# A change to a kernel

A Trainium2 kernel in raw Bass. Each change is traced through the code before it is run; then its result is given, and at the end why.

## The inputs

From the reference program:

~~~python
kernel_name = 'mk_decoder_preln_d1_seqx_r8_6cd3f8'
~~~

The reference program's inputs, by name, type and shape:

~~~text
x: float32 [8, 128, 256]
ctx_2048: float32 [8, 128, 256]
L0_attn_Wq: float32 [256, 256]
L0_attn_bq: float32 [256]
L0_attn_Wk: float32 [256, 64]
L0_attn_bk: float32 [64]
L0_attn_Wv: float32 [256, 64]
L0_attn_bv: float32 [64]
L0_attn_Wo: float32 [256, 256]
L0_attn_bo: float32 [256]
L0_ffn_gate_w: float32 [16, 256]
L0_ffn_sgate_w: float32 [1, 256]
L0_ffn_w13: float32 [16, 352, 256]
L0_ffn_w2: float32 [16, 256, 176]
L0_ffn_shared_gate_up_w: float32 [1408, 256]
L0_ffn_shared_down_w: float32 [256, 704]
~~~

## The kernel

This version passes the check below. Parts that the changes do not touch are left out, as marked.

~~~python
from contextlib import ExitStack
import numpy as np
import concourse.bass as bass
from concourse import mybir
F32 = mybir.dt.float32
F32R = mybir.dt.float32r
BF16 = mybir.dt.bfloat16
U32 = mybir.dt.uint32
U16 = mybir.dt.uint16
ALU = mybir.AluOpType
ACT = mybir.ActivationFunctionType
AX = mybir.AxisListType
B, T, D = 8, 128, 256
NH, DH, NG = 16, 16, 4
# ... lines 15 to 20 stand in the diff
TOPK = 4
NE, HE, HS = 16, 176, 704
HID = NE * HE + HS
NC = -(-HID // 128)
RING = 4
PARTS = 3
NCO = NE + 1
HALF = 512
NHALF = B * T // HALF
HB = B // NHALF
WROW = KC * 256 + D
SCALE = DH ** -0.5
EPS = 1e-5
MASKED = -1e30
WARM = (11, 2, 10, 3)
def decoder_layer(nc, x_in, ctx_in, wqkv_in, bqkv_in, wo_in, bo_in, rope_in, masks_in, gate_in,
                  chunks_in, select_in, ident_in, iota_in, out):
    ctx = ExitStack()
    with ctx:
        def sb(name, shape, dt=F32):
            return ctx.enter_context(nc.sbuf_tensor(name, shape, dt))
        def bank(name, dt=F32):
            return ctx.enter_context(nc.psum_tensor(name, [128, 2048 // mybir.dt.size(dt)], dt))
        def sem(name):
            return ctx.enter_context(nc.semaphore(name))
        ident = sb("ident", [128, 128])
# ... lines 47 to 51 left out
        wo = sb("wo", [128, KC, D])
        bo = sb("bo", [128, D])
        gate = sb("gate", [128, KC, NCO + 1])
        gate_h = sb("gate_h", [128, KC, NCO + 1], F32R)
        gate_l = sb("gate_l", [128, KC, NCO + 1], F32R)
# ... lines 57 to 70 stand in the diff
        xt1 = sb("xt1", [128, KC, 128])
# ... lines 72 to 86 stand in the diff
        values_t = sb("values_t", [128, BLK, 128])
        inv = sb("inv", [128, NH])
        attn = sb("attn", [128, D])
        attn_t = sb("attn_t", [128, KC, 128])
        values_tc = sb("values_tc", [128, BLK, 128])
# ... lines 92 to 94 left out
        mv2 = sb("mv2", [128, 2, 2])
        ve2 = sb("ve2", [128, 2])
        rstd2 = sb("rstd2", [128, 2])
# ... lines 98 to 120 left out
        gu = sb("gu", [128, 2, HALF])
        hid = sb("hid", [128, 2, HALF])
# ... lines 123 to 129 stand in the diff
        ps_g, ps_u, ps_c, ps_y, ps_t = [pb[0], pb[1]], [pb[2], pb[3]], pb[4], [pb[5], pb[6]], pb[7]
        x_first = sem("x_first")
# ... lines 132 to 140 left out
        pads_ready = sem("pads_ready")
# ... lines 142 to 146 left out
        rstd1_ready = sem("rstd1_ready")
# ... lines 148 to 152 left out
        qkv_psum = sem("qkv_psum")
        qkv_ready = sem("qkv_ready")
# ... lines 155 to 161 stand in the diff
        max_ready = [sem("max_ready_s"), sem("max_ready_c")]
        probs_ready = [sem("probs_ready_s"), sem("probs_ready_c")]
        probs_t_psum = [sem("probs_t_psum_s"), sem("probs_t_psum_c")]
        probs_t_ready = [[sem("probs_t_ready_s0"), sem("probs_t_ready_s1")],
                         [sem("probs_t_ready_c0"), sem("probs_t_ready_c1")]]
        values_psum = [sem("values_psum_s"), sem("values_psum_c")]
        values_taken = [sem("values_taken_s"), sem("values_taken_c")]
# ... lines 169 to 172 left out
        attn_t_ready = sem("attn_t_ready")
        wo_psum = sem("wo_psum")
        x2_ready = sem("x2_ready")
        stat_ready = [sem("stat_ready_s"), sem("stat_ready_c")]
        mv_ready = [sem("mv_ready_s"), sem("mv_ready_c")]
# ... lines 178 to 184 stand in the diff
        qtc_ready = sem("qtc_ready")
        x3_ready = sem("x3_ready")
# ... lines 187 to 213 left out
        y_stored = sem("y_stored")
        block = ctx.enter_context(nc.Block())
        SELF, CROSS = 0, 1
        def store(sp, half, pair):
# ... lines 218 to 224 stand in the diff
            sp.dma_start(wqkv[:, :, :], wqkv_in.rearrange("(k p) n -> p k n", p=128)).then_inc(wqkv_loaded, 16)
            sp.dma_start(rope[:, :, :], rope_in).then_inc(rope_loaded, 16)
            sp.dma_start(x[:, 2:B, :], x_in[2:B].rearrange("b p d -> p b d")).then_inc(x_rest, 16)
            sp.dma_start(ctx_sb[:, :, :], ctx_in.rearrange("b p d -> p b d")).then_inc(ctx_loaded, 16)
            sp.dma_start(gate[:, :, :], gate_in.rearrange("(k p) n -> p k n", p=128)).then_inc(gate_loaded, 16)
            sp.dma_start(iota[:, :], iota_in.partition_broadcast(128)).then_inc(gate_loaded, 16)
            def load_chunk(n, c, r):
                if not isinstance(n, int) or n >= RING:
                    sp.wait_ge(wl_ready, n - RING + 1)
                    sp.wait_ge(co_psum, n - RING + 1)
                sp.dma_start(w_raw[:, r, :], chunks_in[bass.ds(c, 1)].rearrange("c p n -> p (c n)")).then_inc(w_loaded[r], 16)
                sp.dma_start(sel[:, r, :].bitcast(U16), select_in[bass.ds(c, 1)].rearrange("c p n -> p (c n)")).then_inc(w_loaded[r], 16)
# ... lines 237 to 242 left out
            for half in range(NHALF):
                for pair in range(2):
                    store(sp, half, pair)
            sp.wait_ge(y_stored, 16 * NHALF * 2)
# ... lines 247 to 262 stand in the diff
            pool.tensor_copy(ident_b[:, :], ident[:, :]).then_inc(ident_b_ready, 1)
            pool.wait_ge(var1_ready, 2)
            pool.tensor_tensor(rstd1[:, 2:B], ve1[:, 2:B], expo[:, 2:B], ALU.pow).then_inc(rstd1_ready, 1)
# ... lines 266 to 268 left out
            for b in range(B):
                ins = pool.tensor_tensor(x2[:, b, :], x[:, b, :], bo[:, :], ALU.add)
            ins.then_inc(xb_ready, 1)
            pool.wait_ge(ctx_loaded, 16)
            def inverse_deviation(kind, b):
                pool.wait_ge(ve_ready[kind], b + 1)
                pool.tensor_tensor(rstd2[:, kind:kind + 1], ve2[:, kind:kind + 1], expo[:, 0:1], ALU.pow
                                   ).then_inc(rstd_ready[kind], 1)
            def pad_context(c):
                if not isinstance(c, int) or c:
                    pool.wait_ge(values_psum[CROSS], 2 * c)
# ... lines 280 to 290 stand in the diff
            with pool.Fori(2, B) as t:
                iteration(t, True, True)
# ... lines 293 to 307 left out
        def _(act):
            act.dma_start(ident[:, :], ident_in).then_inc(ident_loaded, 16)
            act.dma_start(bqkv[:, :], bqkv_in.partition_broadcast(128)).then_inc(rope_loaded, 16)
            act.dma_start(masks[:, :, :].bitcast(U16), masks_in).then_inc(masks_loaded, 16)
            act.dma_start(bo[:, :], bo_in.partition_broadcast(128)).then_inc(wo_loaded, 16)
            act.dma_start(wo[:, :, :], wo_in.rearrange("(k p) n -> p k n", p=128)).then_inc(wo_loaded, 16)
            def front_a(f):
# ... lines 315 to 328 stand in the diff
                    for j in range(BLK):
                        ins = act.activation(probs[:, g, j, :], ps_s[g][:, 128 * j:128 * j + 128], ACT.Exp,
                                             bias=neg_max[:, g, j:j + 1])
                    ins.then_inc(probs_ready[kind], 1)
            def take_probs_t(kind, b, g):
# ... lines 334 to 343 stand in the diff
                               ).then_inc(attn_t_ready, 1)
            def take_xth(b, source):
                act.wait_ge(xt3_psum, b + 1)
                act.activation(xth[:, :, bass.ds(b * T, T)],
                               source[:, 0:KC * 128].rearrange("p (k n) -> p k n", k=KC), ACT.Copy
# ... lines 349 to 353 left out
            def route_exps(half):
# ... lines 355 to 357 left out
                act.activation(ex_g[:, bs], logits[:, bs, NE], ACT.Exp, scale=-1.0).then_inc(exps_ready, 1)
            def take_coefs(half):
                act.wait_ge(coef_psum, half + 1)
                act.activation(coef_t[:, half * HALF:(half + 1) * HALF], ps_w[0:PARTS * NCO, :].bitcast(BF16)[:, 0:HALF],
# ... lines 362 to 385 stand in the diff
                iteration(t, True, True)
            def high_part(n, r, m):
                act.wait_ge(w_loaded[r], 32 * (m + 1))
                if not isinstance(n, int) or n >= RING:
# ... lines 390 to 398 stand in the diff
            route_exps(0)
# ... lines 400 to 406 stand in the diff
                    r = (k + 2) % RING
                    high_part(n + 2, r, q + (k + 2) // RING)
                act.wait_ge(up_psum, 2 * n + 1)
                if not isinstance(n, int) or n >= 2:
# ... lines 411 to 415 left out
                act.activation(hid_h[:, k % 2, :], hid[:, k % 2, :], ACT.Copy).then_inc(hidh_ready, 1)
# ... lines 417 to 442 left out
        def _(dve):
            def one(ap, i):
                return ap[:, bass.ds(i, 1), :].rearrange("p b d -> p (b d)")
# ... lines 446 to 450 left out
            def first_norms(bs):
# ... lines 452 to 458 left out
                dve.tensor_scalar(ve1[:, bs], mv1[:, bs, 1], EPS, None, ALU.add).then_inc(var1_ready, 1)
            def front_n(f):
                dve.wait_ge(xt1_psum, f)
                dve.tensor_scalar(xn1[:, :], one(x, f), mv1[:, bass.ds(f, 1), 0], rstd1[:, bass.ds(f, 1)], ALU.subtract, ALU.mult).then_inc(xn1_ready, 1)
            def front_r(f):
                dve.wait_ge(qkv_psum, f + 1)
                dve.tensor_tensor(qkv[:, :], ps_w[:, 0:QKV], bqkv[:, :], ALU.add).then_inc(qkv_ready, 1)
                dve.wait_ge(qkv_ready, f + 1)
                halves = qkv[:, 0:ROT].rearrange("p (h s i) -> p h s i", s=2, i=DH // 2)
                sines = rope[:, 1, :].rearrange("p (h s i) -> p h s i", s=2, i=DH // 2)
                turn = swapped[:, :].rearrange("p (h s i) -> p h s i", s=2, i=DH // 2)
                dve.tensor_tensor(turned[:, :], qkv[:, 0:ROT], rope[:, 0, :], ALU.mult).then_inc(rope_step, 1)
# ... lines 471 to 493 stand in the diff
                    dve.tensor_reduce(neg_max[:, g, :], ps_s[g].rearrange("p (j n) -> p j n", j=BLK), AX.X, ALU.max,
                                      negate=True).then_inc(max_ready[kind], 1)
            def take_probs_t(kind, b, g):
# ... lines 497 to 506 stand in the diff
                dve.reciprocal(inverse[:, :], heads[:, :, DH]).then_inc(inv_ready[kind], 1)
                dve.wait_ge(inv_ready[kind], b + 1)
                if kind == SELF:
                    heads = heads.rearrange("p (j g) c -> p j g c", j=BLK)
                    dve.tensor_tensor(result[:, :].rearrange("p (g j d) -> p j g d", g=NG, j=BLK), heads[:, :, :, 0:DH],
                                      inverse[:, :].rearrange("p (j g) -> p j g", j=BLK).unsqueeze(3).broadcast_to([128, BLK, NG, DH]),
                                      ALU.mult).then_inc(attn_ready[kind], 1)
# ... lines 514 to 519 left out
            def statistics(kind, b):
                rows, rows_ready = ((x2, x2_ready), (x3, x3_ready))[kind]
                dve.wait_ge(rows_ready, b + 1)
                carry_wait(2 * kind)
                dve.bn_stats(stat2[:, kind, :], one(rows, b)).then_inc(stat_ready[kind], 1)
                dve.wait_ge(stat_ready[kind], b + 1)
                carry_wait(2 * kind + 1)
                dve.bn_aggr(mv2[:, kind, :], stat2[:, kind, :]).then_inc(mv_ready[kind], 1)
# ... lines 528 to 530 left out
            def cross_rows(b):
                normalise(CROSS, b, inv_c, attn_c)
                dve.wait_ge(attn_ready[CROSS], b + 1)
                dve.tensor_tensor(one(x3, b), attn_c[:, :], one(x2, b), ALU.add).then_inc(x3_ready, 1)
            def third_norm(b):
# ... lines 536 to 574 stand in the diff
                if cross_on:
                    take_probs_t(CROSS, t - 1, 0)
                front_k(t + 1)
                if cross_on:
                    take_probs_t(CROSS, t - 1, 1)
                front_v(t + 1)
                if cross_on:
                    take_probs_t(CROSS, t - 1, 3)
                dve.wait_ge(wo_psum, t + 1)
                if isinstance(t, int):
# ... lines 585 to 597 stand in the diff
            dve.wait_ge(rope_loaded, 32)
            front_r(0)
# ... lines 600 to 607 stand in the diff
            dve.tensor_tensor(gate_l[:, :, :], gate[:, :, :], gate_h[:, :, :].bitcast(F32), ALU.subtract
# ... lines 609 to 651 left out
            def route_sum(half):
# ... lines 653 to 655 left out
                link(dve.tensor_tensor(coef[:, bs, 0:NE], picked[:, 0, bs, :], over(ex_inv[:, bs], NE), ALU.mult))
            def route_parts(half):
                bs = slice(half * HB, (half + 1) * HB)
                link(dve.tensor_copy(coef_b[:, bs, 0, :], coef[:, bs, :]))
                link(dve.tensor_tensor(coef_r[:, 0, bs, :], coef[:, bs, :], coef_b[:, bs, 0, :], ALU.subtract))
# ... lines 661 to 668 stand in the diff
            row_max(CROSS, B - 1, 0)
            take_xtl(B - 2, ps_x)
            row_max(CROSS, B - 1, 1)
# ... lines 672 to 680 left out
            def chunk(n, k):
                dve.wait_ge(silu_ready, n + 1)
                dve.wait_ge(up_psum, 2 * n + 2)
                dve.tensor_tensor(gu[:, k % 2, :], silu[:, k % 2, :], ps_u[k % 2][:, :], ALU.mult).then_inc(gu_ready, 1)
# ... lines 685 to 688 left out
                dve.tensor_tensor(hid[:, k % 2, :], gu[:, k % 2, :], ps_c[:, :], ALU.mult).then_inc(hid_ready, 1)
# ... lines 690 to 694 left out
                dve.tensor_copy(y_t[:, 1, :], ps_y[1][:, :]).then_inc(yt_ready, 1)
# ... lines 696 to 702 stand in the diff
                if k == 0:
                    take_xtl(B - 1, ps_w)
# ... lines 705 to 724 left out
        def _(pe):
            def front_a(f):
# ... lines 727 to 729 left out
                for k in range(KC):
                    ins = pe.transpose(ps_w[:, 128 * k:128 * k + 128], xn1[:, 128 * k:128 * k + 128], ident[:, :])
                ins.then_inc(xt1_psum, 1)
            def front_b(f):
                pe.wait_ge(xt1_ready, f + 1)
# ... lines 735 to 758 stand in the diff
            def transpose_probs(kind, b, u):
                for g in (2 * u, 2 * u + 1):
                    pe.wait_ge(probs_ready[kind], 4 * b + g + 1)
                    for j in range(BLK):
                        ins = pe.transpose(ps_s[g][:, 128 * j:128 * j + 128], probs[:, g, j, :], ident[:, :])
                    ins.then_inc(probs_t_psum[kind], 1)
            def values(kind, b, u):
                pe.wait_ge(probs_t_ready[kind][u], 2 * b + 2)
                if kind == SELF:
                    pe.wait_ge(v_ready, b + 1)
                for g in (2 * u, 2 * u + 1):
                    out_rows = slice(PAD * g, PAD * g + PAD)
                    if kind == SELF:
                        ins = pe.matmul(ps_o[out_rows, :], v_pad[:, g, :],
                                        probs_t[:, g, :, :].rearrange("p j n -> p (j n)"), start=True, stop=True)
                        continue
                    for j in range(BLK):
                        ins = pe.matmul(ps_o[out_rows, 128 * j:128 * j + 128], c_pad[:, j, g, :], probs_t[:, g, j, :],
                                        start=True, stop=True)
                ins.then_inc(values_psum[kind], 1)
            def turn_values(kind, b):
                pe.wait_ge(values_taken[kind], b + 1)
                for j in range(BLK):
                    ins = pe.transpose(ps_o[:, 128 * j:128 * j + 128], (values_t if kind == SELF else values_tc)[:, j, :],
                                       ident[:, :])
                ins.then_inc(rows_psum[kind], 1)
            def turn_attn(b):
                pe.wait_ge(attn_ready[SELF], b + 1)
                for k in range(KC):
                    ins = pe.transpose(ps_x[:, 128 * k:128 * k + 128], attn[:, 128 * k:128 * k + 128], ident[:, :])
                ins.then_inc(attn_t_psum, 1)
            def project(b):
                pe.wait_ge(attn_t_ready, b + 1)
                pe.wait_ge(kt_ready, b + 2)
# ... lines 793 to 811 stand in the diff
                for k in range(KC):
                    ins = pe.transpose(target[:, 128 * k:128 * k + 128], xn3[:, 128 * k:128 * k + 128], ident[:, :])
# ... lines 814 to 841 stand in the diff
                    scores(CROSS, c, 1)
# ... lines 843 to 857 stand in the diff
            def three(outs, pairs_h, pairs_l, first, last):
# ... lines 859 to 862 left out
                for i, (w, m) in enumerate(todo):
                    ins = pe.matmul(outs, w, m, start=first and i == 0, stop=last and i == len(todo) - 1,
# ... lines 865 to 873 left out
            def turn_logits(half):
                pe.wait_ge(lt_ready, half + 1)
                for i in range(HB):
                    b = half * HB + i
                    ins = pe.transpose(ps_w[:, (NCO + 1) * i:(NCO + 1) * (i + 1)], logits_t[:, T * b:T * b + T],
                                       ident[0:NCO + 1, 0:NCO + 1])
                ins.then_inc(logits_psum, 1)
            def turn_coefs(half):
                pe.wait_ge(coef_ready, half + 1)
                for i in range(HB):
                    ins = pe.transpose(ps_w[0:PARTS * NCO, :].bitcast(BF16)[:, T * i:T * i + T],
                                       coef_b[:, half * HB + i, :, :].rearrange("p s e -> p (s e)"), ident_b[:, :])
                ins.then_inc(coef_psum, 1)
            def keep_clock(n):
                for _ in range(n):
                    pe.matmul(ps_s[0], zero_b[:, 0:128], zero_b[:, :], start=True, stop=True)
# ... lines 890 to 902 stand in the diff
            pe.wait_ge(wo_loaded, 32)
# ... lines 904 to 906 left out
                iteration(t, True, True)
# ... lines 908 to 919 stand in the diff
            transpose_probs(CROSS, B - 1, 1)
# ... lines 921 to 1009 left out
            for pair in range(2):
                turn_rows(NHALF - 1, pair)
def bf16_bits(table):
    return (table.astype(np.float32).view(np.uint32) >> 16).astype(np.uint16)
def lay_out(inputs):
# ... lines 1015 to 1022 stand in the diff
    freq = (1.0 / f(10000.0) ** (np.arange(half, dtype=f) * f(2.0) / f(DH))).astype(f)
    angle = (np.arange(T, dtype=f)[:, None] * freq[None, :]).astype(f)
    cos, sin = np.cos(angle).astype(f), np.sin(angle).astype(f)
    heads = ROT // DH
    got["rope_in"] = np.stack([np.tile(np.concatenate([cos, cos], 1), (1, heads)),
                               np.tile(np.concatenate([-sin, sin], 1), (1, heads))], axis=1).astype(f)
    i, j = np.arange(T)[:, None], np.arange(T)[None, :]
    seen = [(i >= j) & ((j >= i - 64) | (j < 4)), i >= j]
    got["masks_in"] = np.stack([np.tile(np.where(s, 0.0, MASKED), (1, BLK)) for s in seen], axis=1)
# ... lines 1032 to 1042 left out
    one = (owner.reshape(NC, 1, 128) == np.arange(NCO)[None, :, None])
# ... lines 1044 to 1058 left out
~~~

## The check

Each version is built for the chip and then run in the instruction-level simulator with its race detector on. The run must end, and the outputs must be finite and agree with the reference within bounds. A version can fail by a data race, a semaphore race, a deadlock, NaN or inf, wrong values, a read of memory that it has not written, or a refusal by the build. The simulator fills memory that was never written with NaN and refuses most reads of bytes that still belong to an earlier tile. The race detector takes semaphore waits and drains, with what follows from them, as order. Queue order serves between TensorE's matmuls and transposes, except in the row-tile case below; on another engine it does not order a compute instruction's write after an earlier compute instruction's read, whatever the distance. It also counts as data races, when nothing orders them, two engines on one PSUM bank and 32-partition quadrant, reads included; two matmuls from different row tiles of one tiling mode into one bank and quadrant; and two Pool instructions in which different Q7 cores both read or both write the same 16 partitions, the cores being counted from each operand's start partition. A wait on an engine's compute instruction covers its earlier compute instructions. Most reads of SBUF or PSUM bytes last written under another tensor's name are refused, padding included.

## Change 1, to the kernel above

~~~diff
--- before.py
+++ after.py
@@ -15,6 +15,7 @@
 PAD = 32
 BLK = 4
 ROWT = 4
+STK = 64
 KC = D // 128
 QKV = NH * DH + 2 * NG * DH
 ROT = NH * DH + NG * DH
@@ -57,14 +58,14 @@
         iota = sb("iota", [128, NE])
         expo = sb("expo", [128, B])
         zero_b = sb("zero_b", [128, HALF], BF16)
-        x = sb("x", [128, B + 1, D])
+        x = sb("x", [128, B + 2, D])
         ctx_sb = sb("ctx_sb", [128, B, D])
         x2 = sb("x2", [128, B, D])
         x3 = sb("x3", [128, B, D])
         stat1 = sb("stat1", [128, B, 6])
-        mv1 = sb("mv1", [128, B + 1, 2])
+        mv1 = sb("mv1", [128, B + 2, 2])
         ve1 = sb("ve1", [128, B])
-        rstd1 = sb("rstd1", [128, B + 1])
+        rstd1 = sb("rstd1", [128, B + 2])
         xth = sb("xth", [128, KC, B * T], F32R)
         xtl = sb("xtl", [128, KC, B * T], F32R)
         xn1 = sb("xn1", [128, D])
@@ -72,15 +73,19 @@
         qkv = sb("qkv", [128, QKV])
         turned = sb("turned", [128, ROT])
         swapped = sb("swapped", [128, ROT])
-        q_pad = sb("q_pad", [128, BLK, ROWT, PAD])
-        k_pad = sb("k_pad", [128, NG, PAD])
+        qk = sb("qk", [128, ROT])
+        q_stk = sb("q_stk", [128, NH, STK], F32R)
+        k_stk = sb("k_stk", [128, NG, STK], F32R)
         v_pad = sb("v_pad", [128, NG, PAD])
-        qt = sb("qt", [128, BLK, 128])
-        kt = sb("kt", [128, 128])
-        qc_pad = sb("qc_pad", [128, BLK, ROWT, PAD])
+        qt = sb("qt", [128, 2, BLK, 128], F32R)
+        kt = sb("kt", [128, 2, 128], F32R)
+        xn2 = sb("xn2", [128, D])
+        qc_stk = sb("qc_stk", [128, NH, STK], F32R)
+        ctx_rows = sb("ctx_rows", [128, D])
+        c_stk = sb("c_stk", [128, NH, STK], F32R)
         c_pad = sb("c_pad", [128, BLK, ROWT, PAD])
-        qtc = sb("qtc", [128, BLK, 128])
-        ktc = sb("ktc", [128, BLK, 128])
+        qtc = sb("qtc", [128, 2, BLK, 128], F32R)
+        ktc = sb("ktc", [128, 2, BLK, 128], F32R)
         neg_max = sb("neg_max", [128, ROWT, BLK])
         probs = sb("probs", [128, ROWT, BLK, 128])
         probs_t = sb("probs_t", [128, ROWT, BLK, 128])
@@ -123,7 +128,6 @@
         hid_h = sb("hid_h", [128, 2, HALF], F32R)
         hid_l = sb("hid_l", [128, 2, HALF], F32R)
         y_t = sb("y_t", [128, KC, HALF])
-        y = sb("y", [128, NHALF * 2, 2, D])
         pb = [bank(f"bank{i}") for i in range(8)]
         ps_s = [pb[g][:, :] for g in range(ROWT)]
         ps_x, ps_q, ps_o, ps_w = pb[4], pb[5], pb[6], pb[7]
@@ -155,7 +159,10 @@
         rope_step = sem("rope_step")
         v_ready = sem("v_ready")
         qk_ready = sem("qk_ready")
-        qkt_psum = sem("qkt_psum")
+        qk_high = sem("qk_high")
+        qk_low = sem("qk_low")
+        q_psum = sem("q_psum")
+        k_psum = sem("k_psum")
         qt_ready = sem("qt_ready")
         kt_ready = sem("kt_ready")
         scores_psum = [sem("scores_psum_s"), sem("scores_psum_c")]
@@ -178,7 +185,12 @@
         ve_ready = [sem("ve_ready_s"), sem("ve_ready_c")]
         rstd_ready = [sem("rstd_ready_s"), sem("rstd_ready_c")]
         xn2_ready = sem("xn2_ready")
+        xn2_high = sem("xn2_high")
+        xn2_low = sem("xn2_low")
         c_pad_ready = sem("c_pad_ready")
+        ctx_rows_ready = sem("ctx_rows_ready")
+        ctx_high = sem("ctx_high")
+        ctx_low = sem("ctx_low")
         ct_psum = sem("ct_psum")
         ktc_ready = sem("ktc_ready")
         qc_psum = sem("qc_psum")
@@ -218,7 +230,7 @@
             m = 2 * half + pair
             sp.wait_ge(y_ready, m + 1)
             b = m * 2
-            sp.dma_start(out[b:b + 2].rearrange("b p d -> p b d"), y[:, m, :, :]).then_inc(y_stored, 16)
+            sp.dma_start(out[b:b + 2].rearrange("b p d -> p b d"), x3[:, b:b + 2, :]).then_inc(y_stored, 16)
         @block.sync
         def _(sp):
             sp.dma_start(x[:, 0:2, :], x_in[0:2].rearrange("b p d -> p b d")).then_inc(x_first, 16)
@@ -247,16 +259,17 @@
         @block.gpsimd
         def _(pool):
             pool.memset(zero_b[:, :], 0.0).then_inc(zeros_ready, 1)
-            pool.memset(q_pad[:, :, :, :], 0.0).then_inc(pads_ready, 1)
-            pool.memset(k_pad[:, :, :], 0.0).then_inc(pads_ready, 1)
+            pool.memset(q_stk[:, :, :].bitcast(F32), 0.0).then_inc(pads_ready, 1)
+            pool.memset(k_stk[:, :, :].bitcast(F32), 0.0).then_inc(pads_ready, 1)
             pool.memset(v_pad[:, :, :], 1.0).then_inc(pads_ready, 1)
             pool.memset(expo[:, :], -0.5).then_inc(pads_ready, 1)
-            pool.memset(rstd1[:, B:B + 1], 0.0).then_inc(pads_ready, 1)
-            pool.memset(mv1[:, B:B + 1, :], 0.0).then_inc(pads_ready, 1)
-            pool.memset(qc_pad[:, :, :, :], 0.0).then_inc(pads_ready, 1)
+            pool.memset(rstd1[:, B:B + 2], 0.0).then_inc(pads_ready, 1)
+            pool.memset(mv1[:, B:B + 2, :], 0.0).then_inc(pads_ready, 1)
+            pool.memset(qc_stk[:, :, :].bitcast(F32), 0.0).then_inc(pads_ready, 1)
+            pool.memset(c_stk[:, :, :].bitcast(F32), 0.0).then_inc(pads_ready, 1)
             pool.memset(c_pad[:, :, :, :], 1.0).then_inc(pads_ready, 1)
-            pool.memset(x[:, B, :], 0.0).then_inc(pads_ready, 1)
-            pool.wait_ge(pads_ready, 9)
+            pool.memset(x[:, B:B + 2, :], 0.0).then_inc(pads_ready, 1)
+            pool.wait_ge(pads_ready, 10)
             pool.wait_ge(var1_ready, 1)
             pool.tensor_tensor(rstd1[:, 0:2], ve1[:, 0:2], expo[:, 0:2], ALU.pow).then_inc(rstd1_ready, 1)
             pool.wait_ge(ident_loaded, 16)
@@ -280,11 +293,26 @@
                 pool.tensor_copy(c_pad[:, :, :, 0:DH],
                                  ctx_sb[:, bass.ds(c, 1), :].rearrange("p b (j g d) -> p (b j) g d", j=BLK, g=ROWT)
                                  ).then_inc(c_pad_ready, 1)
+            def stack_context(c):
+                first = isinstance(c, int) and c == 0
+                source = ctx_sb[:, bass.ds(c, 1), :]
+                parts = c_stk[:, :, :].rearrange("p h (s d) -> p h s d", d=DH)
+                if not first:
+                    pool.wait_ge(ct_psum, 2 * c)
+                    pool.wait_ge(ctx_low, c)
+                pool.tensor_copy(parts[:, :, 0:3:2, :], source.rearrange("p b (h d) -> p (b h) d", h=NH)
+                                 .unsqueeze(2).broadcast_to([128, NH, 2, DH])).then_inc(ctx_high, 1)
+                pool.tensor_copy(ctx_rows[:, :], source.rearrange("p b d -> p (b d)")).then_inc(ctx_rows_ready, 1)
+                pool.wait_ge(ctx_high, c + 1)
+                pool.wait_ge(ctx_rows_ready, c + 1)
+                pool.tensor_tensor(parts[:, :, 1, :], ctx_rows[:, :].rearrange("p (h d) -> p h d", h=NH),
+                                   parts[:, :, 0, :].bitcast(F32), ALU.subtract).then_inc(ctx_low, 1)
             def iteration(t, cross_on, tail_on):
                 if cross_on:
                     pad_context(t - 1)
                 if tail_on:
                     inverse_deviation(CROSS, t - 2)
+                stack_context(t)
                 inverse_deviation(SELF, t)
             iteration(0, False, False)
             iteration(1, True, False)
@@ -315,14 +343,18 @@
                 act.wait_ge(xt1_psum, f + 1)
                 act.activation(xt1[:, :, :], ps_w[:, 0:KC * 128].rearrange("p (k n) -> p k n", k=KC), ACT.Copy
                                ).then_inc(xt1_ready, 1)
-            def front_c(f):
-                act.wait_ge(qkt_psum, f + 1)
-                act.activation(qt[:, :, :], ps_q[:, :].rearrange("p (j n) -> p j n", j=BLK), ACT.Copy, scale=SCALE
+            def front_c(f, u):
+                act.wait_ge(q_psum, 2 * f + u + 1)
+                act.activation(qt[:, u, :, :], ps_q[:, :].rearrange("p (j n) -> p j n", j=BLK), ACT.Copy, scale=SCALE
                                ).then_inc(qt_ready, 1)
-            def cross_q(c):
-                act.wait_ge(qc_psum, c + 1)
-                act.activation(qtc[:, :, :], ps_q[:, :].rearrange("p (j n) -> p j n", j=BLK), ACT.Copy, scale=SCALE
+            def cross_q(c, u):
+                act.wait_ge(qc_psum, 2 * c + u + 1)
+                act.activation(qtc[:, u, :, :], ps_q[:, :].rearrange("p (j n) -> p j n", j=BLK), ACT.Copy, scale=SCALE
                                ).then_inc(qtc_ready, 1)
+            def cross_k(c, u):
+                act.wait_ge(ct_psum, 2 * c + u + 1)
+                act.activation(ktc[:, u, :, :], ps_x[:, :].rearrange("p (j n) -> p j n", j=BLK), ACT.Copy
+                               ).then_inc(ktc_ready, 1)
             def exps(kind, b, u):
                 for g in (2 * u, 2 * u + 1):
                     act.wait_ge(max_ready[kind], 4 * b + g + 1)
@@ -334,10 +366,10 @@
                 act.wait_ge(probs_t_psum[kind], 4 * b + g + 1)
                 act.activation(probs_t[:, g, :, :], ps_s[g].rearrange("p (j n) -> p j n", j=BLK), ACT.Copy
                                ).then_inc(probs_t_ready[kind][g // 2], 1)
-            def take_values(b):
-                act.wait_ge(values_psum[CROSS], 2 * b + 2)
-                act.activation(values_tc[:, :, :], ps_o[:, :].rearrange("p (j n) -> p j n", j=BLK), ACT.Copy
-                               ).then_inc(values_taken[CROSS], 1)
+            def take_values(kind, b):
+                act.wait_ge(values_psum[kind], 2 * b + 2)
+                act.activation((values_t if kind == SELF else values_tc)[:, :, :],
+                               ps_o[:, :].rearrange("p (j n) -> p j n", j=BLK), ACT.Copy).then_inc(values_taken[kind], 1)
             def take_attn_t(b):
                 act.wait_ge(attn_t_psum, b + 1)
                 act.activation(attn_t[:, :, :], ps_x[:, 0:KC * 128].rearrange("p (k n) -> p k n", k=KC), ACT.Copy
@@ -362,24 +394,31 @@
                                ACT.Copy).then_inc(coef_t_ready, 1)
             def iteration(t, cross_on, tail_on):
                 if tail_on:
-                    take_values(t - 2)
+                    take_values(CROSS, t - 2)
                 exps(SELF, t, 0)
                 front_a(t + 1)
+                if cross_on:
+                    cross_k(t - 1, 0)
+                    cross_q(t - 1, 0)
                 exps(SELF, t, 1)
                 if cross_on:
-                    cross_q(t - 1)
+                    cross_k(t - 1, 1)
+                    cross_q(t - 1, 1)
                 take_probs_t(SELF, t, 2)
+                take_values(SELF, t)
                 if tail_on:
                     take_xth(t - 2, ps_x)
                 if cross_on:
                     exps(CROSS, t - 1, 0)
                     exps(CROSS, t - 1, 1)
                 take_attn_t(t)
+                front_c(t + 1, 0)
                 if cross_on:
                     take_probs_t(CROSS, t - 1, 2)
-                front_c(t + 1)
+                front_c(t + 1, 1)
             front_a(0)
-            front_c(0)
+            front_c(0, 0)
+            front_c(0, 1)
             iteration(0, False, False)
             iteration(1, True, False)
             with act.Fori(2, B) as t:
@@ -390,9 +429,11 @@
                     act.wait_ge(down_done, n - RING + 1)
                 act.activation(w_h[:, r, :], w_raw[:, r, :], ACT.Copy).then_inc(wh_ready, 1)
             high_part(0, 0, 0)
-            take_values(B - 2)
+            take_values(CROSS, B - 2)
             take_logits_t(0)
-            cross_q(B - 1)
+            for u in range(2):
+                cross_k(B - 1, u)
+                cross_q(B - 1, u)
             high_part(1, 1, 0)
             take_xth(B - 2, ps_x)
             exps(CROSS, B - 1, 0)
@@ -400,7 +441,7 @@
             exps(CROSS, B - 1, 1)
             take_probs_t(CROSS, B - 1, 1)
             take_probs_t(CROSS, B - 1, 2)
-            take_values(B - 1)
+            take_values(CROSS, B - 1)
             take_coefs(0)
             def chunk(n, k, q, ahead=True):
                 if ahead:
@@ -471,23 +512,31 @@
                 dve.tensor_tensor(turn[:, :, 0, :], halves[:, :, 1, :], sines[:, :, 0, :], ALU.mult).then_inc(rope_step, 1)
                 dve.tensor_tensor(turn[:, :, 1, :], halves[:, :, 0, :], sines[:, :, 1, :], ALU.mult).then_inc(rope_step, 1)
             def front_p(f):
+                nq = NH * DH
                 dve.wait_ge(rope_step, 3 * (f + 1))
-                nq = NH * DH
-                dve.tensor_tensor(q_pad[:, :, :, 0:DH].rearrange("p j g d -> p g j d"),
-                                  turned[:, 0:nq].rearrange("p (g j d) -> p g j d", g=NG, j=BLK),
-                                  swapped[:, 0:nq].rearrange("p (g j d) -> p g j d", g=NG, j=BLK), ALU.add
-                                  ).then_inc(qk_ready, 1)
-                dve.tensor_tensor(k_pad[:, :, 0:DH],
-                                  turned[:, nq:ROT].rearrange("p (g d) -> p g d", g=NG),
-                                  swapped[:, nq:ROT].rearrange("p (g d) -> p g d", g=NG), ALU.add).then_inc(qk_ready, 1)
+                dve.tensor_tensor(qk[:, :], turned[:, :], swapped[:, :], ALU.add).then_inc(qk_ready, 1)
+                queries = qk[:, 0:nq].rearrange("p (h d) -> p h d", h=NH)
+                keys = qk[:, nq:ROT].rearrange("p (h d) -> p h d", h=NG)
+                q_parts = q_stk[:, :, :].rearrange("p h (s d) -> p h s d", d=DH)
+                k_parts = k_stk[:, :, :].rearrange("p h (s d) -> p h s d", d=DH)
+                dve.wait_ge(qk_ready, f + 1)
+                dve.tensor_copy(q_parts[:, :, 0:2, :], queries.unsqueeze(2).broadcast_to([128, NH, 2, DH])
+                                ).then_inc(qk_high, 1)
+                dve.tensor_copy(k_parts[:, :, 0:3:2, :], keys.unsqueeze(2).broadcast_to([128, NG, 2, DH])
+                                ).then_inc(qk_high, 1)
+                dve.wait_ge(qk_high, 2 * f + 2)
+                dve.tensor_tensor(q_parts[:, :, 2, :], queries, q_parts[:, :, 0, :].bitcast(F32), ALU.subtract
+                                  ).then_inc(qk_low, 1)
+                dve.tensor_tensor(k_parts[:, :, 1, :], keys, k_parts[:, :, 0, :].bitcast(F32), ALU.subtract
+                                  ).then_inc(qk_low, 1)
             def front_v(f):
                 if not isinstance(f, int) or f:
                     dve.wait_ge(values_psum[SELF], 2 * f)
                 dve.tensor_copy(v_pad[:, :, 0:DH], qkv[:, ROT:QKV].rearrange("p (g d) -> p g d", g=NG)
                                 ).then_inc(v_ready, 1)
             def front_k(f):
-                dve.wait_ge(qkt_psum, f + 1)
-                dve.tensor_copy(kt[:, :], ps_w[:, 0:128]).then_inc(kt_ready, 1)
+                dve.wait_ge(k_psum, f + 1)
+                dve.tensor_copy(kt[:, :, :], ps_w[:, 0:256].rearrange("p (u n) -> p u n", u=2)).then_inc(kt_ready, 1)
             def row_max(kind, b, u):
                 for g in (2 * u, 2 * u + 1):
                     dve.wait_ge(scores_psum[kind], 4 * b + g + 1)
@@ -497,10 +546,6 @@
                 dve.wait_ge(probs_t_psum[kind], 4 * b + g + 1)
                 dve.tensor_copy(probs_t[:, g, :, :], ps_s[g].rearrange("p (j n) -> p j n", j=BLK)
                                 ).then_inc(probs_t_ready[kind][g // 2], 1)
-            def take_values(b):
-                dve.wait_ge(values_psum[SELF], 2 * b + 2)
-                dve.tensor_copy(values_t[:, :, :], ps_o[:, :].rearrange("p (j n) -> p j n", j=BLK)
-                                ).then_inc(values_taken[SELF], 1)
             def normalise(kind, b, inverse, result):
                 dve.wait_ge(rows_psum[kind], b + 1)
                 heads = ps_o[:, :].rearrange("p (h c) -> p h c", h=NH)
@@ -536,39 +581,49 @@
                 dve.wait_ge(rstd_ready[CROSS], b + 1)
                 dve.tensor_scalar(xn3[:, :], one(x3, b), mv2[:, CROSS, 0:1], rstd2[:, CROSS:CROSS + 1],
                                   ALU.subtract, ALU.mult).then_inc(xn3_ready, 1)
+            def second_norm(b):
+                dve.wait_ge(rstd_ready[SELF], b + 1)
+                dve.tensor_scalar(xn2[:, :], one(x2, b), mv2[:, SELF, 0:1], rstd2[:, SELF:SELF + 1],
+                                  ALU.subtract, ALU.mult).then_inc(xn2_ready, 1)
+            def stack_queries(b):
+                queries = xn2[:, :].rearrange("p (h d) -> p h d", h=NH)
+                parts = qc_stk[:, :, :].rearrange("p h (s d) -> p h s d", d=DH)
+                dve.wait_ge(xn2_ready, b + 1)
+                dve.tensor_copy(parts[:, :, 0:2, :], queries.unsqueeze(2).broadcast_to([128, NH, 2, DH])
+                                ).then_inc(xn2_high, 1)
+                dve.wait_ge(xn2_high, b + 1)
+                dve.tensor_tensor(parts[:, :, 2, :], queries, parts[:, :, 0, :].bitcast(F32), ALU.subtract
+                                  ).then_inc(xn2_low, 1)
             def take_xtl(b, source):
                 dve.wait_ge(xth_ready, b + 1)
                 cols = bass.ds(b * T, T)
                 dve.tensor_tensor(xtl[:, :, cols], source[:, 0:KC * 128].rearrange("p (k n) -> p k n", k=KC),
                                   xth[:, :, cols].bitcast(F32), ALU.subtract).then_inc(xtl_ready, 1)
-            def take_keys(c):
-                dve.wait_ge(ct_psum, c + 1)
-                dve.tensor_copy(ktc[:, :, :], ps_x[:, :].rearrange("p (j n) -> p j n", j=BLK)).then_inc(ktc_ready, 1)
             def iteration(t, cross_on, tail_on):
-                front_n(t + 1)
+                if cross_on:
+                    second_norm(t - 1)
                 row_max(SELF, t, 0)
+                if cross_on:
+                    stack_queries(t - 1)
+                row_max(SELF, t, 1)
                 if tail_on:
                     cross_rows(t - 2)
-                row_max(SELF, t, 1)
-                if not cross_on and not tail_on:
+                if not cross_on:
                     dve.wait_ge(x_rest, 16)
                     first_norms(slice(2, B))
-                if cross_on:
-                    take_keys(t - 1)
                 if tail_on:
                     statistics(CROSS, t - 2)
                 take_probs_t(SELF, t, 0)
                 take_probs_t(SELF, t, 1)
                 if tail_on:
                     third_norm(t - 2)
+                front_r(t + 1)
                 take_probs_t(SELF, t, 3)
-                front_r(t + 1)
                 if cross_on:
                     row_max(CROSS, t - 1, 0)
-                take_values(t)
+                front_p(t + 1)
                 if tail_on:
                     take_xtl(t - 2, ps_x)
-                front_p(t + 1)
                 if cross_on:
                     row_max(CROSS, t - 1, 1)
                 normalise(SELF, t, inv, attn)
@@ -585,13 +640,11 @@
                     dve.wait_ge(xb_ready, 1)
                 dve.tensor_tensor(one(x2, t), ps_w[:, 0:D], one(x2, t), ALU.add).then_inc(x2_ready, 1)
                 statistics(SELF, t)
-                dve.wait_ge(rstd_ready[SELF], t + 1)
-                dve.tensor_scalar(qc_pad[:, :, :, 0:DH],
-                                  one(x2, t).rearrange("p (j g d) -> p j g d", j=BLK, g=ROWT),
-                                  mv2[:, SELF, 0:1], rstd2[:, SELF:SELF + 1], ALU.subtract, ALU.mult
-                                  ).then_inc(xn2_ready, 1)
+                if isinstance(t, int):
+                    dve.wait_ge(rstd1_ready, 2)
+                front_n(t + 2)
             dve.wait_ge(x_first, 16)
-            dve.wait_ge(pads_ready, 9)
+            dve.wait_ge(pads_ready, 10)
             first_norms(slice(0, 2))
             dve.wait_ge(rstd1_ready, 1)
             front_n(0)
@@ -600,8 +653,8 @@
             front_p(0)
             front_v(0)
             front_k(0)
+            front_n(1)
             iteration(0, False, False)
-            dve.wait_ge(rstd1_ready, 2)
             dve.wait_ge(gate_loaded, 32)
             dve.tensor_copy(gate_h[:, :, :], gate[:, :, :]).then_inc(gate_h_ready, 1)
             dve.wait_ge(gate_h_ready, 1)
@@ -661,8 +714,9 @@
                 link(dve.tensor_copy(coef_b[:, bs, 1, :], coef_r[:, 0, bs, :]))
                 link(dve.tensor_tensor(coef_r[:, 1, bs, :], coef_r[:, 0, bs, :], coef_b[:, bs, 1, :], ALU.subtract))
                 dve.tensor_copy(coef_b[:, bs, 2, :], coef_r[:, 1, bs, :]).then_inc(coef_ready, 1)
+            second_norm(B - 1)
+            stack_queries(B - 1)
             cross_rows(B - 2)
-            take_keys(B - 1)
             statistics(CROSS, B - 2)
             third_norm(B - 2)
             route_shift(0)
@@ -696,7 +750,7 @@
             def sum_rows(half, pair):
                 m = 2 * half + pair
                 dve.wait_ge(y_psum, m + 1)
-                dve.tensor_tensor(y[:, m, :, :], ps_t[:, :].rearrange("p (b d) -> p b d", b=2),
+                dve.tensor_tensor(x3[:, 2 * m:2 * m + 2, :], ps_t[:, :].rearrange("p (b d) -> p b d", b=2),
                                   x3[:, 2 * m:2 * m + 2, :], ALU.add).then_inc(y_ready, 1)
             for k in range(RING):
                 chunk(k, k)
@@ -735,24 +789,31 @@
                 for k in range(KC):
                     ins = pe.matmul(ps_w[:, 0:QKV], xt1[:, k, :], wqkv[:, k, :], start=k == 0, stop=k == KC - 1)
                 ins.then_inc(qkv_psum, 1)
-            def front_c(f):
-                pe.wait_ge(qk_ready, 2 * f + 2)
-                if not isinstance(f, int) or f >= 2:
-                    pe.wait_ge(qtc_ready, f - 1)
+            def stacked(parts, first):
+                return parts[:, first:first + 2, :].rearrange("p h s -> p (h s)").bitcast(F32)
+            def front_c(f, u):
+                pe.wait_ge(qk_low, 2 * f + 2)
+                if u:
+                    pe.wait_ge(qt_ready, 2 * f + 1)
+                elif not isinstance(f, int) or f >= 2:
+                    pe.wait_ge(qtc_ready, 2 * (f - 1))
                 for j in range(BLK):
-                    pe.transpose(ps_q[:, 128 * j:128 * j + 128], q_pad[:, j, :, :].rearrange("p g d -> p (g d)"),
-                                 ident[:, :])
-                pe.transpose(ps_w[:, 0:128], k_pad[:, :, :].rearrange("p g d -> p (g d)"), ident[:, :]
-                             ).then_inc(qkt_psum, 1)
+                    first = 2 * BLK * u + 2 * j
+                    ins = pe.transpose(ps_q[:, 128 * j:128 * j + 128], stacked(q_stk, first), ident[:, :])
+                ins.then_inc(q_psum, 1)
+                if u == 0:
+                    for v in range(2):
+                        ins = pe.transpose(ps_w[:, 128 * v:128 * v + 128], stacked(k_stk, 2 * v), ident[:, :])
+                    ins.then_inc(k_psum, 1)
             def scores(kind, b, u):
                 queries = qt if kind == SELF else qtc
                 for g in (2 * u, 2 * u + 1):
                     pe.matmul(ps_s[g], ident_b[:, :], masks[:, kind, :], start=True, stop=False)
                 for j in range(BLK):
                     for g in (2 * u, 2 * u + 1):
-                        rows = slice(PAD * g, PAD * g + DH)
-                        keys = kt[rows, :] if kind == SELF else ktc[rows, j, :]
-                        ins = pe.matmul(ps_s[g][:, 128 * j:128 * j + 128], queries[rows, j, :], keys,
+                        rows = slice(STK * (g % 2), STK * (g % 2) + STK)
+                        keys = kt[rows, u, :] if kind == SELF else ktc[rows, u, j, :]
+                        ins = pe.matmul(ps_s[g][:, 128 * j:128 * j + 128], queries[rows, u, j, :], keys,
                                         start=False, stop=j == BLK - 1)
                         if j == BLK - 1:
                             ins.then_inc(scores_psum[kind], 1)
@@ -793,19 +854,26 @@
                 for k in range(KC):
                     ins = pe.matmul(ps_w[:, 0:D], attn_t[:, k, :], wo[:, k, :], start=k == 0, stop=k == KC - 1)
                 ins.then_inc(wo_psum, 1)
-            def cross_keys(c):
-                pe.wait_ge(c_pad_ready, c + 1)
-                pe.wait_ge(attn_t_ready, c + 1)
+            def cross_keys(c, u):
+                pe.wait_ge(ctx_high, c + 1)
+                pe.wait_ge(ctx_low, c + 1)
+                if u:
+                    pe.wait_ge(ktc_ready, 2 * c + 1)
+                else:
+                    pe.wait_ge(attn_t_ready, c + 1)
                 for j in range(BLK):
-                    ins = pe.transpose(ps_x[:, 128 * j:128 * j + 128],
-                                       c_pad[:, j, :, :].rearrange("p g d -> p (g d)"), ident[:, :])
+                    first = BLK * j + 2 * u
+                    ins = pe.transpose(ps_x[:, 128 * j:128 * j + 128], stacked(c_stk, first), ident[:, :])
                 ins.then_inc(ct_psum, 1)
-            def cross_queries(c):
-                pe.wait_ge(xn2_ready, c + 1)
-                pe.wait_ge(qt_ready, c + 2)
+            def cross_queries(c, u):
+                pe.wait_ge(xn2_low, c + 1)
+                if u:
+                    pe.wait_ge(qtc_ready, 2 * c + 1)
+                else:
+                    pe.wait_ge(qt_ready, 2 * (c + 2))
                 for j in range(BLK):
-                    ins = pe.transpose(ps_q[:, 128 * j:128 * j + 128],
-                                       qc_pad[:, j, :, :].rearrange("p g d -> p (g d)"), ident[:, :])
+                    first = BLK * j + 2 * u
+                    ins = pe.transpose(ps_q[:, 128 * j:128 * j + 128], stacked(qc_stk, first), ident[:, :])
                 ins.then_inc(qc_psum, 1)
             def third_norm(b, target):
                 pe.wait_ge(xn3_ready, b + 1)
@@ -814,28 +882,35 @@
                 ins.then_inc(xt3_psum, 1)
             def iteration(t, cross_on, tail_on):
                 c = t - 1
-                pe.wait_ge(qt_ready, t + 1)
+                pe.wait_ge(qt_ready, 2 * t + 1)
                 pe.wait_ge(kt_ready, t + 1)
                 scores(SELF, t, 0)
                 if tail_on:
                     turn_values(CROSS, t - 2)
+                pe.wait_ge(qt_ready, 2 * t + 2)
                 scores(SELF, t, 1)
                 front_a(t + 1)
                 if cross_on:
-                    cross_keys(c)
-                    cross_queries(c)
+                    cross_keys(c, 0)
+                    cross_queries(c, 0)
                 transpose_probs(SELF, t, 0)
                 front_b(t + 1)
+                if cross_on:
+                    cross_keys(c, 1)
+                    cross_queries(c, 1)
                 transpose_probs(SELF, t, 1)
                 if cross_on:
-                    pe.wait_ge(qtc_ready, t)
-                    pe.wait_ge(ktc_ready, t)
+                    pe.wait_ge(qtc_ready, 2 * t - 1)
+                    pe.wait_ge(ktc_ready, 2 * t - 1)
                     pe.wait_ge(probs_t_ready[SELF][0], 2 * t + 2)
                     scores(CROSS, c, 0)
                 if tail_on:
                     pe.wait_ge(attn_ready[CROSS], t - 1)
                 values(SELF, t, 0)
                 values(SELF, t, 1)
+                if cross_on:
+                    pe.wait_ge(qtc_ready, 2 * t)
+                    pe.wait_ge(ktc_ready, 2 * t)
                 if tail_on:
                     third_norm(t - 2, ps_x)
                 if cross_on:
@@ -843,15 +918,14 @@
                 turn_values(SELF, t)
                 if cross_on:
                     transpose_probs(CROSS, c, 0)
-                front_c(t + 1)
+                front_c(t + 1, 0)
                 if tail_on:
                     pe.wait_ge(xtl_ready, t - 1)
-                elif cross_on:
-                    pe.wait_ge(ktc_ready, t)
                 turn_attn(t)
                 if cross_on:
                     transpose_probs(CROSS, c, 1)
                 project(t)
+                front_c(t + 1, 1)
                 if cross_on:
                     values(CROSS, c, 0)
                     values(CROSS, c, 1)
@@ -890,13 +964,14 @@
             pe.wait_ge(zeros_ready, 1)
             keep_clock(WARM[0])
             pe.wait_ge(ident_loaded, 16)
-            pe.wait_ge(pads_ready, 9)
+            pe.wait_ge(pads_ready, 10)
             front_a(0)
             keep_clock(WARM[1])
             pe.wait_ge(wqkv_loaded, 16)
             front_b(0)
             keep_clock(WARM[2])
-            front_c(0)
+            front_c(0, 0)
+            front_c(0, 1)
             keep_clock(WARM[3])
             pe.wait_ge(ident_b_ready, 1)
             pe.wait_ge(masks_loaded, 16)
@@ -908,12 +983,14 @@
             pe.wait_ge(x2_ready, B)
             route_logits(0)
             turn_values(CROSS, B - 2)
-            cross_keys(B - 1)
-            cross_queries(B - 1)
+            cross_keys(B - 1, 0)
+            cross_queries(B - 1, 0)
             turn_logits(0)
-            pe.wait_ge(qtc_ready, B)
-            pe.wait_ge(ktc_ready, B)
+            cross_keys(B - 1, 1)
+            cross_queries(B - 1, 1)
             scores(CROSS, B - 1, 0)
+            pe.wait_ge(qtc_ready, 2 * B)
+            pe.wait_ge(ktc_ready, 2 * B)
             third_norm(B - 2, ps_x)
             scores(CROSS, B - 1, 1)
             transpose_probs(CROSS, B - 1, 0)
@@ -1015,8 +1092,10 @@
     a = {k: np.asarray(v) for k, v in inputs.items()}
     f = np.float32
     got = {"x_in": a["x"], "ctx_in": a["ctx_2048"]}
-    got["wqkv_in"] = np.concatenate([a["L0_attn_Wq"], a["L0_attn_Wk"], a["L0_attn_Wv"]], axis=1)
-    got["bqkv_in"] = np.concatenate([a["L0_attn_bq"], a["L0_attn_bk"], a["L0_attn_bv"]])
+    heads = np.arange(NH).reshape(2, 2, BLK).transpose(0, 2, 1).reshape(-1)
+    columns = (heads[:, None] * DH + np.arange(DH)).reshape(-1)
+    got["wqkv_in"] = np.concatenate([a["L0_attn_Wq"][:, columns], a["L0_attn_Wk"], a["L0_attn_Wv"]], axis=1)
+    got["bqkv_in"] = np.concatenate([a["L0_attn_bq"][columns], a["L0_attn_bk"], a["L0_attn_bv"]])
     got["wo_in"] = a["L0_attn_Wo"]
     got["bo_in"] = a["L0_attn_bo"]
     half = DH // 2
~~~

### Trace

1. Hunks in order.
 - Constants and buffers: STK=64; x, mv1 and rstd1 grow to B+2; q_pad, k_pad, qc_pad and y go; qk, q_stk, k_stk, xn2, qc_stk, ctx_rows and c_stk arrive; qt, kt, qtc and ktc gain a dim of 2 and F32R.
 - Semaphores: qkt_psum splits into q_psum and k_psum; high/low semaphores are added.
 - SP: `store` reads x3.
 - Pool: memsets and pads_ready 10; `stack_context`.
 - ACT: halves of front_c, cross_q and cross_k; take_values for both kinds.
 - DVE: front_p, front_k, second_norm, stack_queries, iteration order, sum_rows into x3.
 - PE: front_c, scores, cross_keys, cross_queries, iteration, prologue, epilogue.
 - Host: permuted query columns.

2. Space. Added: 1024+8+4+1280+4096+1024+4096+1024+1024+4096+1024+4096+4096+4096 = 30988 bytes per partition. Removed: 11264 of pads and transposes plus 8192 of y = 19456. Growth is about 11.5 KB. Some declarations are left out, so the total cannot be formed; nothing printed points at the limit.

3. pads_ready. The memsets are q_stk, k_stk, v_pad, expo, rstd1, mv1, qc_stk, c_stk, c_pad and x: ten. Pool, DVE and PE all wait for 10. Slot 3 of each stack keeps its zero, so the transposes read no unwritten bytes.

4. Values. Query parts are (high, high, low, 0) and key parts (high, low, high, 0), so the K=64 product is hh+hl+lh. The host order is (u, j, gg); `first = 2 * BLK * u + 2 * j` selects heads with g=2u and g=2u+1, and `rows = slice(STK * (g % 2), ...)` matches. Cross uses head 4j+g at `BLK * j + 2 * u`, which also agrees. SCALE is 0.25, so scaling the rounded parts is exact.

5. Do two row tiles meet in one PSUM bank? Each ps_s[g] receives K=64 matmuls only from row tile g%2; the mask matmul before them has K=128, another tiling mode. No conflict appears.

6. ps_q. front_c(0,1) waits qt_ready 1. At t=0, front_c(1,0) follows `pe.wait_ge(qt_ready, 2 * t + 2)` = 2. At t=3, cross_queries(2,0) waits qt_ready 8, and front_c(4,0) waits qtc_ready 6, which covers both halves of c=2. In the epilogue cross_queries(7,0) waits 18, the last of nine pairs. Each overwrite is ordered.

7. ps_x. cross_keys(c,0) waits attn_t_ready c+1, and u=1 waits ktc_ready 2c+1. third_norm and turn_attn follow `pe.wait_ge(ktc_ready, 2 * t)`, which replaces the dropped elif. In the epilogue, scores(CROSS,7,0) is covered by the waits for 15 inside cross_keys(7,1) and cross_queries(7,1). Closed.

8. DVE reuse. qk rewritten in front_p(t+1): PE waited qk_low for f=t, and DVE later waits k_psum and scores. qkv rewritten by front_r(t+1) after front_v(t) read it: statistics in iteration t-1 waits x2_ready, set by a later DVE instruction; for t=0, kt_ready and the scores wait carry it. mv2 is read by second_norm, and stack_queries waits xn2_ready before statistics rewrites it. x3 updated in place by sum_rows sits behind y_psum. These hold.

9. front_n(t+2). At t=0 it waits rstd1_ready 2, which Pool posts after first_norms of the same iteration. At t=7 it reads index 9 of ten, which is zeroed. It waits xt1_psum 9, met by front_a(8) in that iteration. No cycle.

10. stack_context on Pool. c=0 skips the waits; c=1 waits ct_psum 2 and ctx_low 1. PE posts ct_psum 2 in iteration 1 from ctx_low 1, so progress is possible. ctx_rows is guarded by ctx_low.

11. Waits that left with removed blocks. The old cross_keys began with `pe.wait_ge(c_pad_ready, c + 1)`; the new one waits ctx_high and ctx_low. But `values` for CROSS still reads `c_pad[:, j, g, :]`, and its own wait is only `probs_t_ready[kind][u]`. Does anything else order Pool's c_pad write before that read?

12. For t>=2: Pool's iteration t runs pad_context(t-1) and then inverse_deviation(CROSS, t-2). Its rstd_ready reaches DVE third_norm, then xn3_ready, then PE third_norm(t-2) ahead of values(CROSS, t-1). A wait on a Pool compute instruction covers its earlier compute instructions, so c>=1 inside the loop is ordered.

13. For t=1, tail_on is False. Pool runs inverse_deviation(SELF,0), then pad_context(0), stack_context(1) and inverse_deviation(SELF,1). The signals after the c_pad write are ctx_high 2, ctx_low 2 and rstd_ready[SELF] 2. PE waits ctx_low 2 only in cross_keys(1,0) of iteration 2, and DVE waits rstd_ready[SELF] 2 only in second_norm(1) of iteration 2.

14. In iteration 1 PE's links to Pool are ctx_low 1 and, through xn2_low 1, rstd_ready[SELF] 1; both precede pad_context(0). ACT's exps and the probability copies lead back to scores alone. So values(CROSS,0), late in PE's iteration 1, reads c_pad with nothing ordering Pool's `tensor_copy(c_pad[:, :, :, 0:DH], ...)` before it. The Trainium skill says engines run in parallel and synchronise only through semaphores; being early in time is not an order. PE lines 904 to 906 are left out, but they lie between the wo_loaded wait and the loop body, where only the first iterations fit.

15. Weighing. Steps 2 to 10 close. The missing edge on c_pad at c=0 holds on every schedule, since no semaphore path exists. In simulated time the small copy probably lands first, so values would likely be right, but the race detector should report the Pool write against the PE read. Forecast: a data race.

Verdict before the run: it fails with a data race (chance of passing: 5 in 100).

### Result

The version failed with a data race.

~~~text
RaceCondition: Single-core race (core 0)
READ(c_pad) without proper synchronization with prior op WRITE(c_pad) which is Pool instruction #32, but this READ is only synchronized with Pool instructions through #31.
Prior Instruction I-271 :  PL TensorCopy out=[dt.float32@c_pad_set:[[512, 128], [32, 16], [1, 16]]] in=[dt.float32@ctx_sb_set:[[2048, 128], [1, 256]]]  update:S[c_pad_ready]++1
Current Instruction I-1967 :  PE Matmult wait:S[probs_t_ready_c0]>=2 out=[dt.float32@bank6_set:[[512, 32], [1, 128]]] in=[dt.float32@probs_t_set:[[2048, 128], [1, 128]], dt.float32@c_pad_set:[[512, 128], [1, 32]]] start_tensor_calc=True stop_tensor_calc=True tile_size=(128, 32) tile_position=(0, 0) 
~~~

## Trying a fix

Steps 11 to 14 found this: `values(CROSS, 0, 0)` is I-1967, reading c_pad after probs_t_ready_c0 alone, while the write is I-271, Pool #32, with PE ordered only through #31. A `c_pad_ready` wait in `values` guards both halves of every block at the reader itself.

~~~diff
--- before.py
+++ after.py
@@ -828,4 +828,6 @@
                 if kind == SELF:
                     pe.wait_ge(v_ready, b + 1)
+                else:
+                    pe.wait_ge(c_pad_ready, b + 1)
                 for g in (2 * u, 2 * u + 1):
                     out_rows = slice(PAD * g, PAD * g + PAD)
~~~

Count `b + 1` is posted by `pad_context(b)`, so the copy precedes every read. Pool's next copy waits for `values_psum[CROSS]` at `2 * (b + 1)`, after both PE waits, so its increment cannot race with them. The copy needs only the preceding block's values, so no cycle forms. No space is added. The remaining risk is a fault that the first report hid, in reordered stages or left-out lines. Chance of passing: 88 in 100.

The patched version passed the check.

The run confirms that the wait closes the fault and that nothing else in the patched version is reported; it was not run on a chip. The patch cures the fault and gives up only an unguarded start of the cross `values`. The forecast's "The copy needs only the preceding block's values" is false: queued before it on Pool are also `stack_context(t - 1)`, with its `ct_psum` wait from block 1 on, and `inverse_deviation`.

## Why change 1 failed

A read of another engine's write needs a path of semaphore waits or drains from the write itself, or from a later compute instruction of the writing engine; the race detector's rule supplies the second half. In the passing kernel PE's `cross_keys` began with `pe.wait_ge(c_pad_ready, c + 1)`, ahead of `values` on the same queue, so that one wait protected both readers of c_pad.

The Trainium skill's big-picture page calls unsynchronised concurrent access to the same memory a real hazard. On a chip, a late copy would feed the memset's ones to the matmul. The copy starts far ahead of the read, so a chip would likely read correctly, without a guarantee; not run.

The trace in hindsight. The forecast was right, by the true cause. Steps 11, 13 and 14 decided it, and they hold; step 13's list of signals leaves out ctx_rows_ready 2, on which only Pool waits in the printed code. Its "only in cross_keys(1,0)" is too narrow, since `cross_keys(1, 1)` of the same iteration waits for ctx_low 2 as well, and step 14's list of links leaves out ctx_high 1; neither gives an order before `values(CROSS, 0, 0)`. Step 12 covers c from 1 to 6 only; the Pool lines for c=7 are left out, and step 14 also leans on left-out PE lines by an argument about their place. Step 15's remark that the copy "probably lands first" fits the report, which names the write as the prior instruction and the read as the current one. That the patched version passed with only this wait added settles the space doubt of step 2 and, for the simulator, the orders closed in steps 5 to 10.

To carry over. When a change moves one consumer of a buffer to a new buffer and takes its wait along, look for other readers of the old buffer on that engine that lived on the removed wait, and trace the first trips separately, where the loop's other links are still absent.
